# A change to a kernel

A Trainium2 kernel in raw Bass. Each change is traced through the code before it is run; then its result is given, and at the end why.

## The inputs

From the reference program:

~~~python
kernel_name = 'mk_lm_tower_d1_tok_ids1024_r4_0212c5'
~~~

The reference program's inputs, by name, type and shape:

~~~text
x: int32 [64, 128]
L0_tok_level_emb: float32 [32, 256]
L0_attn_Wq: float32 [256, 256]
L0_attn_Wkv: float32 [512, 256]
L0_attn_Wproj: float32 [256, 256]
L0_attn_bproj: float32 [256]
L0_ffn_gate_w: float32 [8, 256]
L0_ffn_gate_b: float32 [8]
L0_ffn_expert_w: float32 [8, 256, 256]
L0_ffn_expert_b: float32 [8, 256]
~~~

## The kernel

This version passes the check below. Parts that the changes do not touch are left out, as marked.

~~~python
from contextlib import ExitStack
import concourse.bass as bass
from concourse import mybir
F32, F32R, BF16 = mybir.dt.float32, mybir.dt.float32r, mybir.dt.bfloat16
I8, I16, I32 = mybir.dt.int8, mybir.dt.int16, mybir.dt.int32
ALU = mybir.AluOpType
ACT = mybir.ActivationFunctionType
AX = mybir.AxisListType
B, N, C = 64, 128, 256
L, H, D = 32, 16, 16
E, K = 8, 2
SCALE_EMB, EPS = 0.15, 1e-5
OPEN, CLOSE = (40, 91, 123), (41, 93, 125)
QF = 16.0
LB = 8
NBLK = L // LB
NT = 4
G = B // NT
# ... lines 19 to 29 stand in the diff
        def sb(name, shape, dt=F32):
            return ctx.enter_context(nc.sbuf_tensor(name, shape, dt))
        def sem(name):
            return ctx.enter_context(nc.semaphore(name))
# ... lines 34 to 40 left out
        lower = sb("lower", [128, E, E], BF16)
        ident = sb("ident", [128, 128], BF16)
        identF = sb("identF", [128, 128])
        is_low = sb("is_low", [24, 1])
# ... lines 45 to 53 left out
        mhalf = sb("mhalf", [128, 1])
# ... lines 55 to 60 left out
        w_b = {n: sb(f"w{n}_b", [128, KC, C], BF16) for n in "kqvp"}
        gw = sb("gw", [128, KC, E])
        gbB = sb("gbB", [128, E])
        gw2 = sb("gw2", [128, KC, 2, E], F32R)
        ebs = sb("ebs", [3 * E, C])
        eb3 = sb("eb3", [3 * E, C], F32R)
# ... lines 67 to 94 left out
        hbp = sb("hbp", [64, C], F32R)
# ... lines 96 to 106 left out
        z8 = sb("z8", [128, KC, NT * 128], I8)
        zq = sb("zq", [128, KC, NT * 128], BF16)
        st2 = sb("st2", [128, NT, 6])
        mv2 = sb("mv2", [128, NT, 2])
        nmean = sb("nmean", [128, NT])
        ve2 = sb("ve2", [128, NT])
        rs2 = sb("rs2", [128, NT])
        xc = [w_f["kq"[t // 2]][:, t % 2, :] for t in range(NT)]
# ... lines 115 to 117 left out
        lg = sb("lg", [128, NT, E])
        ntop = sb("ntop", [128, NT])
        lgm = sb("lgm", [128, NT, E])
        gt = sb("gt", [128, NT, E, E], BF16)
        eq = sb("eq", [128, NT, E, E], BF16)
        rank = sb("rank", [128, NT, E])
        exg = sb("exg", [128, NT, E])
        kept = sb("kept", [128, NT, E])
        gsum = sb("gsum", [128, NT])
        grec = sb("grec", [128, NT])
        gate = sb("gate", [128, NT, E])
        gate3 = sb("gate3", [128, NT, 3, E], F32R)
        gateT = sb("gateT", [3 * E, NT * 128], F32R)
        h1 = [w_f["kq"[t // 2]][:, t % 2, :] for t in range(NT)]
# ... lines 132 to 139 left out
        bank = [ctx.enter_context(nc.psum_tensor(f"bank{i}", [128, 512], F32)) for i in range(8)]
        ps_xqT = bank[0][:, 0:KC * L // 2].bitcast(BF16).rearrange("p (k l) -> p k l", k=KC)
        ps_qk = bank[1][:, 0:2 * KC * L].rearrange("p (w k l) -> p w k l", w=2, k=KC)
        ps_v = bank[2][:, 0:C]
        ps_levT = bank[3][:, 0:B // 2].bitcast(BF16)
        ps_cnt = bank[4][:, 0:G]
        ps_deep = bank[5][0:1, 0:1]
        ps_cntT = bank[6][:, 0:B]
        ps_s = bank[0][:, 0:H * LB].rearrange("p (h l) -> p h l", h=H)
# ... lines 149 to 159 stand in the diff
        gw_in, gb_in, eb_in = sem("gw_in"), sem("gb_in"), sem("eb_in")
        ew_in = [sem(f"ew_in{n}") for n in range(YT)]
        lev_out, levB_in = sem("lev_out"), sem("levB_in")
# ... lines 163 to 166 left out
        rs1_ready, ewl_ready, rs2_ready = sem("rs1_ready"), sem("ewl_ready"), sem("rs2_ready")
        hb_sum, hb_low = sem("hb_sum"), sem("hb_low")
# ... lines 169 to 176 left out
        lev8_ready, eb3_ready = sem("lev8_ready"), sem("eb3_ready")
        pick_ready, deep_ready = sem("pick_ready"), sem("deep_ready")
        sel_ready, gwl_ready = sem("sel_ready"), sem("gwl_ready")
        q_blk_ready, s8_ready, exl_ready = sem("q_blk_ready"), sem("s8_ready"), sem("exl_ready")
# ... lines 181 to 187 stand in the diff
        e_ready, own_ready, ewh_ready = sem("e_ready"), sem("own_ready"), sem("ewh_ready")
        hb_high, gwh_ready = sem("hb_high"), sem("gwh_ready")
        z8_ready, xh_ready, exg_ready = sem("z8_ready"), sem("xh_ready"), sem("exg_ready")
        gateT_ready, act_staged, h1_ready = sem("gateT_ready"), sem("act_staged"), sem("h1_ready")
        q8k8_ready, v8_ready = sem("q8k8_ready"), sem("v8_ready")
        centred = sem("centred")
# ... lines 194 to 196 left out
        s_ps, den_ps, z_ps, h1_ps, xnT_ps = (sem(n) for n in ("s_ps", "den_ps", "z_ps", "h1_ps", "xnT_ps"))
        lg_ps, gT_ps, bias_ps, y_ps, o_ps = (sem(n) for n in ("lg_ps", "gT_ps", "bias_ps", "y_ps", "o_ps"))
# ... lines 199 to 201 left out
        def by_act(n):
            g, q = divmod(n, PAIRS)
            return YT * g + q // 2 + LAG < SLOTS or q % 2 == 0
        def act_pairs(n):
            return sum(by_act(m) for m in range(n))
# ... lines 207 to 212 stand in the diff
        @block.sync
        def _(sp):
            sp.dma_start(tok[:, :], x).then_inc(tok_in, 16)
            for w in W_ORDER[0:2]:
                sp.dma_start(w_f[w][:, :, :], w_dram[w]).then_inc(w_in[w], 16)
            sp.dma_start(bp2[:, :], bproj.rearrange("(a c) -> a c", a=1).broadcast_to([64, C])).then_inc(bp_in, 16)
# ... lines 219 to 221 left out
            sp.dma_start(gbB[:, :], gb.rearrange("(a e) -> a e", a=1).broadcast_to([128, E])).then_inc(gb_in, 16)
            sp.dma_start(ebs[:, :], eb.rearrange("(a e) c -> a e c", a=1).broadcast_to([3, E, C])).then_inc(eb_in, 16)
# ... lines 224 to 228 left out
            for g in range(NT):
                sp.dma_start(levB[32 * g:32 * g + 32, :],
                             lev_dram[G * g:G * (g + 1), :].rearrange("(a j) n -> a (j n)", a=1)
                             .broadcast_to([32, G * N])).then_inc(levB_in, 16)
# ... lines 233 to 268 left out
            with sp.If(more > 0):
# ... lines 270 to 272 left out
                sp.wait_ge(dve_staged, DVE_FIRST + (NBLK - 1) * NT * PAIRS)
# ... lines 274 to 278 left out
        def _(pool):
# ... lines 280 to 283 left out
            p.memset(mhalf[:, :], -0.5).then_inc(pool_s, 1)
# ... lines 285 to 288 left out
            p.tensor_tensor(rs1[:, :], ve1[:, :], mhalf[0:L, :], ALU.pow).then_inc(rs1_ready, 1)
            pool.wait_ge(rs1_ready, 1)
            pool.wait_ge(bp_in, 16)
            p.tensor_tensor(hb[:, :], h0[:, :], bp2[:, :], ALU.add).then_inc(hb_sum, 1)
            pool.wait_ge(hb_high, 1)
            p.tensor_tensor(hbp[32:64, :], hb[32:64, :], hbp[32:64, :].bitcast(F32), ALU.subtract).then_inc(hb_low, 1)
            pool.wait_ge(hb_low, 1)
            def low_weights(n):
                pool.wait_ge(ewh_ready, n + 1)
                for k in range(KC):
                    p.tensor_tensor(ewl[:, n, k, :], ews[:, n % 2, k, :], ewh[:, n, k, :].bitcast(F32), ALU.subtract)\
                        .then_inc(ewl_ready, 1)
# ... lines 301 to 309 stand in the diff
            one_block(0)
            pool.wait_ge(deep_ready, 1)
            more = pool.value_load(deep[0:1, 0:1], min_val=0, max_val=B)
# ... lines 313 to 320 stand in the diff
            act.dma_start(emb2[:, :], emb.rearrange("(a l) c -> a l c", a=1).broadcast_to([2, L, C]))\
                .then_inc(emb_in, 16)
            def quantise(n):
                w = W_ORDER[n]
                act.wait_ge(w_in[w], 16)
                a.activation(w_8[w][:, :, :], w_f[w][:, :, :], ACT.Copy, scale=QF).then_inc(w8_ready, 1)
                act.wait_ge(w8_ready, n + 1)
                a.activation(w_b[w][:, :, :], w_8[w][:, :, :], ACT.Copy, scale=1 / QF).then_inc(wb_ready, 1)
            def high_weights(n):
                act.wait_ge(ew_in[n], 16)
                a.activation(ewh[:, n, :, :], ews[:, n % 2, :, :], ACT.Copy).then_inc(ewh_ready, 1)
# ... lines 332 to 335 left out
            a.activation(hbp[:, :], hb[:, :], ACT.Copy).then_inc(hb_high, 1)
            act.wait_ge(qk_ps, 1)
            a.activation(q8[:, :, :], ps_qk[:, 0], ACT.Copy, scale=QF).then_inc(q8k8_ready, 1)
            a.activation(k8[:, :, :], ps_qk[:, 1], ACT.Copy, scale=QF).then_inc(q8k8_ready, 1)
            act.wait_ge(q8k8_ready, 2)
            a.activation(kT4[:, :, :, :], k8[:, :, :].rearrange("p k (a l) -> p k a l", a=1)
                         .broadcast_to([128, KC, 4, L]), ACT.Copy, scale=1 / QF).then_inc(kT_ready, 1)
            act.wait_ge(v_ps, 1)
            a.activation(v8[:, :], ps_v, ACT.Copy, scale=QF).then_inc(v8_ready, 1)
            def one_block(blk):
                first = isinstance(blk, int)
                act.wait_ge(s8_ready, blk + 1)
                a.activation(ex[:, :, :], s8[0:L, :, :], ACT.Exp, scale=1 / QF).then_inc(e_ready, 1)
                a.activation(exh[:, :, :], s8[0:L, :, :], ACT.Exp, scale=1 / QF).then_inc(e_ready, 1)
                if first:
                    act.wait_ge(cntT_ps, 1)
                    a.activation(cnt16[:, :], ps_cntT[0:L, :], ACT.Copy, scale=1 / QF).then_inc(cnt16_ready, 1)
                for i in range(4):
                    own = s8[32 * i:32 * i + 32, :, :].rearrange("p (a b) l -> p a b l", a=H4)[:, :, i, :]
                    a.activation(ex_own[32 * i:32 * i + 32, :, :], own, ACT.Exp, scale=1 / QF).then_inc(own_ready, 1)
                if first:
                    high_weights(0)
                    quantise(3)
                if first:
                    act.wait_ge(gw_in, 16)
# ... lines 361 to 387 stand in the diff
                    for q in pairs:
                        if by_act(PAIRS * g + q):
                            act.wait_ge(o_ps, PAIRS * g + q + 1)
                            b0 = G * g + 2 * q
                            a.activation(stage[:, b0:b0 + 2, :].rearrange("p b c -> p (b c)"), ps_o[q % 2][:, :],
                                         ACT.Copy).then_inc(act_staged, 1)
                for s in range(SLOTS + LAG):
                    g, n = divmod(s - LAG, YT)
                    if s >= LAG:
                        move(g, range(2 * n, 2 * n + 2))
            one_block(0)
            act.wait_ge(deep_ready, 1)
            more = act.value_load(deep[0:1, 0:1], min_val=0, max_val=B)
# ... lines 401 to 408 stand in the diff
            done = [0, 0]
            def mark(ins, blk=None):
                done[blk is not None] += 1
                ins.then_inc(dve_s, 1)
                return done[1] if blk is not None else done[0]
            def need(n, blk=None):
                dve.wait_ge(dve_s, n if blk is None else done[0] + STEPS * blk + n)
            def flat(c, n):
                return col[:, 0:c].rearrange("p (c a) -> p c a", a=1).broadcast_to([128, c, n])
# ... lines 418 to 422 left out
            for n, (value, op) in enumerate(((127, ALU.bitwise_and), (31, ALU.bitwise_and), (63, ALU.bitwise_and),
# ... lines 424 to 436 left out
            v.tensor_scalar(ident[:, :], col[:, :], part_f[:, 0:1], None, ALU.is_equal).then_inc(ident_ready, 1)
# ... lines 438 to 481 left out
            def one_block(blk):
                done[1] = 0
                first = isinstance(blk, int)
                def step(ins):
                    return mark(ins, blk)
                def after(n):
                    need(n, blk)
# ... lines 489 to 530 left out
                if not first:
                    v.tensor_scalar(lev8[:, :], lev8[:, :], float(LB), None, ALU.add).then_inc(lev8_ready, 1)
                    v.tensor_scalar(lev32[:, :], lev32[:, :], float(-LB), None, ALU.add).then_inc(lev8_ready, 1)
                    dve.wait_ge(lev8_ready, 2 * blk + 0)
                v.tensor_scalar(sel[:, :, :], flat(LB, G)[0:64], lev32[0:64, :], None, ALU.is_equal).then_inc(sel_ready, 1)
                c = cntT[:, :].rearrange("p (g a j) -> p g a j", g=NT, a=1).broadcast_to([128, NT, LB, G])
                dve.wait_ge(own_ready, 4 * blk + 4)
                def probabilities(i):
# ... lines 539 to 542 left out
                    v.tensor_tensor(p16[i % 2][:, :, :, :], ps_den[i], own, ALU.mult).then_inc(p16_ready, 1)
                probabilities(0)
                for i in range(H4):
# ... lines 546 to 548 left out
                    v.tensor_tensor(pc[:, i], p16[i % 2][:, :, :, :], c, ALU.mult).then_inc(pc_ready, 1)
                def picks(quarters):
                    for i in quarters:
                        at = slice(i * G * N // 4, (i + 1) * G * N // 4)
                        v.tensor_scalar(pick[:, :, :].rearrange("p j n -> p (j n)")[:, at], levB[:, at], lev8[:, :], None,
                                        ALU.is_equal).then_inc(pick_ready, 1)
                if first:
                    v.tensor_tensor(lower[:, :, :], col[:, 0:E].rearrange("p (a f) -> p a f", a=1)
                                    .broadcast_to([128, E, E]), flat(E, E), ALU.is_lt)
                    dve.wait_ge(eb_in, 16)
# ... lines 559 to 637 stand in the diff
                    order = FIRST_ORDER if t == 0 else range(E)
                    if odd == 0:
                        dve.wait_ge(y_ps, SLOTS * blk + s + 1)
                    base = E * (NT * blk + t)
                    at, y, g = acc[t % 2][:, odd, :], y_bank(s)[:, odd * C:(odd + 1) * C], gate[:, t, e:e + 1]
                    if e == 0:
                        if t >= 2:
                            dve.wait_ge(res_ready, NT * blk + t - 1)
                        ins = v.tensor_scalar(at, y, g, None, ALU.mult)
                    elif e == 1:
                        dve.wait_ge(h1_ready, NT * blk + t + 1)
                        ins = v.scalar_tensor_tensor(at, y, g, h1[t], ALU.mult, ALU.add)
                    else:
                        dve.wait_ge(y_read, base + order.index(e - 2) + 1)
                        ins = v.scalar_tensor_tensor(at, y, g, at, ALU.mult, ALU.add)
                    ins.then_inc(y_read, 1)
                def result(t):
                    out3 = row3[t % 2]
                    dve.wait_ge(y_read, E * (NT * blk + t + 1))
                    v.tensor_tensor(res[:, :], acc[t % 2][:, 0, :], acc[t % 2][:, 1, :], ALU.add).then_inc(res_ready, 1)
                    dve.wait_ge(res_ready, NT * blk + t + 1)
                    if t >= 2:
                        dve.wait_ge(rows_in[t - 2], 16 * PARTS * (blk + 1))
                    v.tensor_copy(out3[:, 0, :], res[:, :]).then_inc(row_high, 1)
                    dve.wait_ge(row_high, NT * blk + t + 1)
                    v.tensor_tensor(rest[:, :], res[:, :], out3[:, 0, :], ALU.subtract).then_inc(rest_ready, 1)
                    dve.wait_ge(rest_ready, NT * blk + t + 1)
                    v.tensor_copy(out3[:, 1, :], rest[:, :]).then_inc(row_mid, 1)
                    dve.wait_ge(row_mid, NT * blk + t + 1)
                    v.tensor_tensor(out3[:, 2, :], rest[:, :], out3[:, 1, :], ALU.subtract).then_inc(row_low, 1)
                def move(g, pairs):
                    for q in pairs:
                        if first and by_act(PAIRS * g + q):
# ... lines 671 to 673 left out
                        at = stage[:, b0:b0 + 2, :].rearrange("p b c -> p (b c)")
                        if first:
# ... lines 676 to 689 stand in the diff
                        g, n = divmod(s - LAG, YT)
                        move(g, range(2 * n, 2 * n + 2))
# ... lines 692 to 698 stand in the diff
            with dve.If(more > 0):
                dve.wait_ge(stored, 16 * (STORES_PER_PASS + 1))
                with dve.Fori(1, NBLK) as blk:
                    one_block(blk)
                dve.wait_ge(res_ready, NT * NBLK)
            dve.wait_ge(res_ready, NT)
# ... lines 705 to 711 stand in the diff
            pe.wait_ge(ident_ready, 1)
            pe.wait_ge(xq_ready, 1)
            for k in range(KC):
                ins = nc.tensor.transpose(ps_xqT[:, k, :], xq[:, k * 128:(k + 1) * 128], ident[0:L, 0:L])
            ins.then_inc(xqT_ps, 1)
            pe.wait_ge(xqT_ready, 1)
            pe.wait_ge(wb_ready, 2)
            for i, w in enumerate("qk"):
                for m in range(KC):
                    for k in range(KC):
                        ins = mm(ps_qk[:, i, m, :], w_b[w][:, k, m * 128:(m + 1) * 128], xqT4[:, k, 0, :],
                                 start=(k == 0), stop=(k == KC - 1))
            ins.then_inc(qk_ps, 1)
            pe.wait_ge(wb_ready, 3)
            for k in range(KC):
                ins = mm(ps_v, xqT4[:, k, :, :].rearrange("p a l -> p (a l)"), w_b["v"][:, k, :],
                         start=(k == 0), stop=(k == KC - 1))
            ins.then_inc(v_ps, 1)
# ... lines 730 to 732 left out
            mm(ps_deep, deep_flag[:, :], ones[0:64, :], start=True, stop=True).then_inc(deep_ps, 1)
            def one_block(blk):
                first = isinstance(blk, int)
                if not first:
                    pe.wait_ge(dve_staged, NT * PAIRS * (blk - 1) + DVE_FIRST)
                if first:
                    pe.wait_ge(onehot_ready, 1)
                    for j in range(G):
                        ins = mm(ps_cnt[:, j:j + 1], onehot.rearrange("p g l j -> p (g l) j")[:, :, j], ones[:, :],
                                 start=True, stop=True)
                    ins.then_inc(cnt_ps, 1)
                if first:
                    pe.wait_ge(kT_ready, 1)
                for k in range(KC):
                    pe.wait_ge(q_blk_ready, KC * blk + k + 1)
                    ins = mm(ps_s[:, 8 * k:8 * k + 8, :], kT4[:, k, :, :].rearrange("p a l -> p (a l)"), q_blk[:, k],
# ... lines 749 to 758 stand in the diff
                mm(ps_sum, exh[:, :, :].rearrange("p h l -> p (h l)"), cnt16[:, :], start=True, stop=False)
                mm(ps_sum, exl[:, :, :].rearrange("p h l -> p (h l)"), cnt16[:, :], start=False, stop=True)\
                    .then_inc(sum_ps, 1)
                if first:
                    warm(4)
                if first:
                    pe.wait_ge(cntT_ready, 1)
                    pe.wait_ge(deep_ready, 1)
                for i in range(H4):
                    for part in range(PARTS):
                        if i == 0:
                            pe.wait_ge(rden_ready, PARTS * blk + part + 1)
                        ins = mm(ps_den[i], sel_h[:, 4 * i:4 * i + 4, :].rearrange("p a l -> p (a l)"),
                                 rden_x[:, part].rearrange("p l (g j) -> p g l j", g=NT),
                                 start=(part == 0), stop=(part == PARTS - 1))
                    ins.then_inc(den_ps, 1)
                for i in range(H4):
                    if first and i:
                        warm(1, bank[0])
                    pe.wait_ge(pc_ready, H4 * blk + i + 1)
                    if first:
                        pe.wait_ge(v_ready, i + 1)
                    at = 64 * (i % 2)
                    ins = mm(ps_z[i // 2][at:at + 64, :], v_blk[:, i].rearrange("p a d -> p (a d)"),
                             pc[:, i].rearrange("p g l j -> p (g l j)"), start=True, stop=True)
# ... lines 784 to 803 stand in the diff
                        ins = nc.tensor.transpose(ps_xnT[t][:, k, :], xn2[t][:, k * 128:(k + 1) * 128], identF[:, :])
                    ins.then_inc(xnT_ps, 1)
                def products(o, t, k, high, low, start, stop):
                    mm(o, xh[:, t, k, :], high, start=start, stop=False)
                    mm(o, xh[:, t, k, :], low, start=False, stop=False)
# ... lines 809 to 822 stand in the diff
                    if k == 0 and s >= 5:
                        read = E * NT * blk + 2 * (s - 4 if s < 8 else s - 2)
                        pe.wait_ge(y_read, read + 1 if s == 5 else read)
                    if first and t == 0:
                        pe.wait_ge(ewl_ready, KC * n + k + 1)
# ... lines 828 to 834 stand in the diff
                            if g == 0:
                                pe.wait_ge(pick_ready, 4 * (blk + 1))
                            pe.wait_ge(rows_in[g], 16 * PARTS * (blk + 1))
                        n = PAIRS * g + q
                        if n < 2:
                            pe.wait_ge(y_read, E * NT * blk + 2 * (n + 4))
                        else:
                            if not first:
                                pe.wait_ge(dve_staged, NT * PAIRS * (blk - 1) + DVE_FIRST + n - 1)
                            elif by_act(n - 2):
# ... lines 845 to 848 left out
                        for half in range(2):
                            j = 2 * q + half
                            ins = mm(ps_o[q % 2][:, half * C:(half + 1) * C],
# ... lines 852 to 888 stand in the diff
                with pe.Fori(1, NBLK) as blk:
                    one_block(blk)
                pe.wait_ge(dve_staged, NT * PAIRS * (NBLK - 1) + DVE_FIRST)
# ... lines 892 to 922 left out
~~~

## The check

Each version is built for the chip and then run in the instruction-level simulator with its race detector on. The run must end, and the outputs must be finite and agree with the reference within bounds. A version can fail by a data race, a semaphore race, a deadlock, NaN or inf, wrong values, a read of memory that it has not written, or a refusal by the build. The simulator fills memory that was never written with NaN and refuses most reads of bytes that still belong to an earlier tile.

## Change 1, to the kernel above

~~~diff
--- before.py
+++ after.py
@@ -19,11 +19,12 @@
 KC = C // 128
 H4 = H // 4
 PARTS = 3
-PAIR = NT // 2
+PARTIES = ((0,), (1, 2, 3))
+NP = len(PARTIES)
 PAIRS = G // 2
 YT = E // 2
 SLOTS = NT * YT
-LAG = 8
+LAG = 7
 def layer_kernel(nc, x, emb, wqT, wkT, wvT, wpT, bproj, gwT, gb, ew, eb, out, lev_dram):
     ctx = ExitStack()
     with ctx:
@@ -149,11 +150,11 @@
         ps_sum = bank[1][:, 0:B]
         ps_den = [bank[4 + i][:, :].rearrange("p (g l j) -> p g l j", g=NT, l=LB) for i in range(H4)]
         ps_z = [bank[2], bank[3]]
-        ps_h = [bank[0], bank[1]]
+        ps_h = [bank[b][:, C * half:C * half + C] for b, half in ((0, 0), (1, 0), (1, 1), (0, 1))]
         ps_xnT = [bank[4 + t][:, 0:C].rearrange("p (k r) -> p k r", k=KC) for t in range(NT)]
         ps_lg = bank[3][:, 0:NT * 2 * E].rearrange("p (t a e) -> p t a e", t=NT, a=2)
         ps_gT = bank[3][0:3 * E, :]
-        ps_y = [bank[i] for i in (4, 5, 2)]
+        ps_y = [bank[i] for i in (4, 2, 5)]
         ps_o = [bank[6], bank[7]]
         tok_in, emb_in, bp_in = sem("tok_in"), sem("emb_in"), sem("bp_in")
         w_in = {n: sem(f"w{n}_in") for n in "kqvp"}
@@ -181,7 +182,7 @@
         rden_ready, p16_ready, zq_ready = sem("rden_ready"), sem("p16_ready"), sem("zq_ready")
         pc_ready, ve2_ready, xn2_ready = sem("pc_ready"), sem("ve2_ready"), sem("xn2_ready")
         nmean_ready = sem("nmean_ready")
-        gate_ready, y_read = sem("gate_ready"), sem("y_read")
+        gate_ready, y_read, lg_read = sem("gate_ready"), sem("y_read"), sem("lg_read")
         top_ready, xl_ready, res_ready = sem("top_ready"), sem("xl_ready"), sem("res_ready")
         dve_staged = sem("dve_staged")
         w8_ready, wb_ready, cnt16_ready = sem("w8_ready"), sem("wb_ready"), sem("cnt16_ready")
@@ -207,6 +208,8 @@
         DVE_FIRST = NT * PAIRS - act_pairs(NT * PAIRS)
         STORES_PER_PASS = B // OUT_CHUNK
         FIRST_ORDER = (0, 2, 1, 3, 4, 5, 6, 7)
+        def party(t):
+            return int(t > 0)
         def y_bank(s):
             return (ps_y + ps_o)[s] if s < 5 else ps_y[(s - 5) % 3]
         block = ctx.enter_context(nc.Block())
@@ -301,9 +304,10 @@
             for n in range(YT - 1):
                 low_weights(n)
             def one_block(blk):
-                for i in range(PAIR):
-                    pool.wait_ge(ve2_ready, PAIR * blk + i + 1)
-                    p.tensor_tensor(rs2[:, 2 * i:2 * i + 2], ve2[:, 2 * i:2 * i + 2], mhalf[:, :].broadcast_to([128, 2]),
+                for i, ts in enumerate(PARTIES):
+                    n = len(ts)
+                    pool.wait_ge(ve2_ready, NP * blk + i + 1)
+                    p.tensor_tensor(rs2[:, ts[0]:ts[0] + n], ve2[:, ts[0]:ts[0] + n], mhalf[:, :].broadcast_to([128, n]),
                                     ALU.pow).then_inc(rs2_ready, 1)
                 if isinstance(blk, int):
                     low_weights(YT - 1)
@@ -313,8 +317,8 @@
             with pool.If(more > 0):
                 with pool.Fori(1, NBLK) as blk:
                     one_block(blk)
-                pool.wait_ge(rs2_ready, PAIR * NBLK)
-            pool.wait_ge(rs2_ready, PAIR)
+                pool.wait_ge(rs2_ready, NP * NBLK)
+            pool.wait_ge(rs2_ready, NP)
         @block.scalar
         def _(act):
             a = nc.scalar
@@ -361,27 +365,41 @@
                     a.activation(gw2[:, :, 0, :], gw[:, :, :], ACT.Copy).then_inc(gwh_ready, 1)
                     high_weights(1)
                     high_weights(2)
-                for k, cols in ((0, slice(0, 512)), (1, slice(0, 256)), (1, slice(256, 512))):
+                for k, cols in ((0, slice(0, 512)), (1, slice(0, 128)), (1, slice(128, 512))):
                     act.wait_ge(z_ps, KC * blk + k + 1)
                     a.activation(z8[:, k, cols], ps_z[k][:, cols], ACT.Copy, scale=1 / QF).then_inc(z8_ready, 1)
                 if first:
                     high_weights(YT - 1)
-                for t in range(NT):
-                    act.wait_ge(nmean_ready, PAIR * blk + t // 2 + 1)
-                    a.activation(xc[t], ps_h[t // 2][:, C * (t % 2):C * (t % 2) + C], ACT.Identity,
-                                 bias=nmean[:, t:t + 1]).then_inc(centred, 1)
-                for t in range(NT):
+                def centre(t):
+                    act.wait_ge(nmean_ready, NP * blk + party(t) + 1)
+                    a.activation(xc[t], ps_h[t], ACT.Identity, bias=nmean[:, t:t + 1]).then_inc(centred, 1)
+                def high_rows(t):
                     act.wait_ge(xnT_ps, NT * blk + t + 1)
                     a.activation(xh[:, t, :, :], ps_xnT[t], ACT.Copy).then_inc(xh_ready, 1)
-                act.wait_ge(top_ready, blk + 1)
-                a.activation(exg[:, :, :], lgm[:, :, :], ACT.Exp).then_inc(exg_ready, 1)
-                act.wait_ge(gT_ps, blk + 1)
-                for i in range(PAIR):
-                    a.activation(gateT[:, 256 * i:256 * i + 256], ps_gT[:, 256 * i:256 * i + 256], ACT.Copy)\
-                        .then_inc(gateT_ready, 1)
-                for t in range(NT):
-                    act.wait_ge(bias_ps, PAIR * blk + t // 2 + 1)
-                    a.activation(h1[t], ps_h[t // 2][:, C * (t % 2):C * (t % 2) + C], ACT.Copy).then_inc(h1_ready, 1)
+                def gate_exps(i):
+                    ts = slice(PARTIES[i][0], PARTIES[i][-1] + 1)
+                    act.wait_ge(top_ready, NP * blk + i + 1)
+                    a.activation(exg[:, ts, :], lgm[:, ts, :], ACT.Exp).then_inc(exg_ready, 1)
+                def gates(i):
+                    cols = slice(128 * PARTIES[i][0], 128 * PARTIES[i][-1] + 128)
+                    act.wait_ge(gT_ps, NP * blk + i + 1)
+                    a.activation(gateT[:, cols], ps_gT[:, cols], ACT.Copy).then_inc(gateT_ready, 1)
+                def attended(t):
+                    act.wait_ge(bias_ps, NP * blk + party(t) + 1)
+                    a.activation(h1[t], ps_h[t], ACT.Copy).then_inc(h1_ready, 1)
+                centre(0)
+                high_rows(0)
+                for t in PARTIES[1]:
+                    centre(t)
+                gate_exps(0)
+                for t in PARTIES[1]:
+                    high_rows(t)
+                gates(0)
+                attended(0)
+                gate_exps(1)
+                gates(1)
+                for t in PARTIES[1]:
+                    attended(t)
                 def move(g, pairs):
                     if not first:
                         return
@@ -401,8 +419,8 @@
             with act.If(more > 0):
                 with act.Fori(1, NBLK) as blk:
                     one_block(blk)
-                act.wait_ge(gateT_ready, PAIR * NBLK)
-            act.wait_ge(gateT_ready, PAIR)
+                act.wait_ge(gateT_ready, NP * NBLK)
+            act.wait_ge(gateT_ready, NP)
         @block.vector
         def _(dve):
             v = nc.vector
@@ -559,79 +577,99 @@
                     b1 = step(v.tensor_copy(eb3[:, :], ebs[:, :]))
                     dve.wait_ge(levB_in, 16 * NT)
                 picks(range(0, 1))
-                for i in range(PAIR):
+                for i, cols in enumerate((slice(0, 128), slice(128, 512))):
                     dve.wait_ge(z8_ready, 3 * blk + i + 2)
-                    v.tensor_scalar(zq[:, :, 256 * i:256 * i + 256], z8[:, :, 256 * i:256 * i + 256], 1 / QF, None,
-                                    ALU.mult).then_inc(zq_ready, 1)
+                    v.tensor_scalar(zq[:, :, cols], z8[:, :, cols], 1 / QF, None, ALU.mult).then_inc(zq_ready, 1)
                 if first:
                     dve.wait_ge(gwh_ready, 1)
                     v.tensor_tensor(gw2[:, :, 1, :], gw[:, :, :], gw2[:, :, 0, :].bitcast(F32), ALU.subtract).then_inc(gwl_ready, 1)
-                def norm_stats(i):
-                    dve.wait_ge(h1_ps, PAIR * blk + i + 1)
-                    for t in (2 * i, 2 * i + 1):
-                        n = step(v.bn_stats(st2[:, t], ps_h[i][:, C * (t % 2):C * (t % 2) + C]))
+                def norm_stats(t):
+                    dve.wait_ge(h1_ps, 3 * blk + (1, 2, 2, 3)[t])
+                    return step(v.bn_stats(st2[:, t], ps_h[t]))
+                def norm_mean(i, n):
                     after(n)
                     if not first:
                         v.memset(tick[0:1, 0:1], 0.0)
-                    for t in (2 * i, 2 * i + 1):
+                    for t in PARTIES[i]:
                         n = step(v.bn_aggr(mv2[:, t], st2[:, t]))
-                    after(n)
-                    v.tensor_scalar(ve2[:, 2 * i:2 * i + 2], mv2[:, 2 * i:2 * i + 2, 1], EPS, None, ALU.add)\
-                        .then_inc(ve2_ready, 1)
-                    v.tensor_scalar(nmean[:, 2 * i:2 * i + 2], mv2[:, 2 * i:2 * i + 2, 0], -1.0, None, ALU.mult)\
-                        .then_inc(nmean_ready, 1)
+                    return n
+                def norm_eps(i, n):
+                    ts = slice(PARTIES[i][0], PARTIES[i][-1] + 1)
+                    after(n)
+                    v.tensor_scalar(ve2[:, ts], mv2[:, ts, 1], EPS, None, ALU.add).then_inc(ve2_ready, 1)
+                    v.tensor_scalar(nmean[:, ts], mv2[:, ts, 0], -1.0, None, ALU.mult).then_inc(nmean_ready, 1)
                 def norm(t):
-                    if t % 2 == 0:
-                        dve.wait_ge(rs2_ready, PAIR * blk + t // 2 + 1)
+                    dve.wait_ge(rs2_ready, NP * blk + party(t) + 1)
                     dve.wait_ge(centred, NT * blk + t + 1)
                     v.tensor_scalar(xn2[t], xc[t], rs2[:, t:t + 1], None, ALU.mult).then_inc(xn2_ready, 1)
-                norm_stats(0)
-                norm_stats(1)
-                norm(0)
-                norm(1)
-                if first:
-                    after(b1)
-                    b2 = step(v.scalar_tensor_tensor(ebs[:, :], eb3[:, :].bitcast(F32), -2.0, ebs[:, :], ALU.mult, ALU.add))
-                norm(2)
-                norm(3)
-                for t in range(NT):
+                def low_rows(t):
                     dve.wait_ge(xh_ready, NT * blk + t + 1)
                     v.tensor_tensor(xl[:, t, :, :], ps_xnT[t], xh[:, t, :, :].bitcast(F32), ALU.subtract)\
                         .then_inc(xl_ready, 1)
-                if first:
-                    after(b2)
-                    v.scalar_tensor_tensor(eb3[:, :], ebs[:, :], is_low[:, :], eb3[:, :].bitcast(F32),
-                                           ALU.mult, ALU.add).then_inc(eb3_ready, 1)
-                if first:
-                    dve.wait_ge(gb_in, 16)
-                dve.wait_ge(lg_ps, blk + 1)
-                after(step(v.tensor_tensor(lg[:, :, :], ps_lg[:, :, 1], gbB[:, :].rearrange("p (a e) -> p a e", a=1)
-                                           .broadcast_to([128, NT, E]), ALU.add)))
-                after(step(v.tensor_tensor(lg[:, :, :], ps_lg[:, :, 0], lg[:, :, :], ALU.add)))
-                f = lg[:, :, :].rearrange("p t (a f) -> p t a f", a=1).broadcast_to([128, NT, E, E])
-                e = lg[:, :, :].rearrange("p t (e a) -> p t e a", a=1).broadcast_to([128, NT, E, E])
-                tied = step(v.tensor_tensor(eq[:, :, :, :], f, e, ALU.is_equal))
-                v.tensor_tensor(gt[:, :, :, :], f, e, ALU.is_gt)
-                top = step(v.tensor_reduce(ntop[:, :], lg[:, :, :], axis=AX.X, op=ALU.max, negate=True))
-                after(tied)
-                tied = step(v.tensor_tensor(eq[:, :, :, :], eq[:, :, :, :], lower[:, :, :].rearrange("p (a e) f -> p a e f", a=1)
-                                            .broadcast_to([128, NT, E, E]), ALU.mult))
-                after(top)
-                v.tensor_tensor(lgm[:, :, :], lg[:, :, :], ntop[:, :].rearrange("p (t a) -> p t a", a=1)
-                                .broadcast_to([128, NT, E]), ALU.add).then_inc(top_ready, 1)
-                after(tied)
-                after(step(v.tensor_tensor(gt[:, :, :, :], gt[:, :, :, :], eq[:, :, :, :], ALU.add)))
-                after(step(v.tensor_reduce(rank[:, :, :], gt[:, :, :, :], axis=AX.X, op=ALU.add)))
-                dve.wait_ge(exg_ready, blk + 1)
-                after(step(v.scalar_tensor_tensor(kept[:, :, :], rank[:, :, :], K - 0.5, exg[:, :, :], ALU.is_lt, ALU.mult)))
-                after(step(v.tensor_reduce(gsum[:, :], kept[:, :, :], axis=AX.X, op=ALU.add)))
-                after(step(v.reciprocal(grec[:, :], gsum[:, :])))
-                over = grec[:, :].rearrange("p (t a) -> p t a", a=1).broadcast_to([128, NT, E])
-                v.tensor_tensor(gate[:, :, :], kept[:, :, :], over, ALU.mult)
-                v.tensor_tensor(gate3[:, :, 0, :], kept[:, :, :], over, ALU.mult)
-                after(step(v.tensor_tensor(gate3[:, :, 1, :], kept[:, :, :], over, ALU.mult)))
-                v.tensor_tensor(gate3[:, :, 2, :], gate[:, :, :], gate3[:, :, 0, :].bitcast(F32), ALU.subtract)\
-                    .then_inc(gate_ready, 1)
+                def low_logits(i):
+                    ts, m = slice(PARTIES[i][0], PARTIES[i][-1] + 1), len(PARTIES[i])
+                    if first and i == 0:
+                        dve.wait_ge(gb_in, 16)
+                    dve.wait_ge(lg_ps, NP * blk + i + 1)
+                    return step(v.tensor_tensor(lg[:, ts, :], ps_lg[:, ts, 1], gbB[:, :].rearrange("p (a e) -> p a e", a=1)
+                                                .broadcast_to([128, m, E]), ALU.add))
+                def all_logits(i, n):
+                    ts = slice(PARTIES[i][0], PARTIES[i][-1] + 1)
+                    after(n)
+                    v.tensor_tensor(lg[:, ts, :], ps_lg[:, ts, 0], lg[:, ts, :], ALU.add).then_inc(lg_read, 1)
+                def compared(i):
+                    ts, m = slice(PARTIES[i][0], PARTIES[i][-1] + 1), len(PARTIES[i])
+                    dve.wait_ge(lg_read, NP * blk + i + 1)
+                    f = lg[:, ts, :].rearrange("p t (a f) -> p t a f", a=1).broadcast_to([128, m, E, E])
+                    e = lg[:, ts, :].rearrange("p t (e a) -> p t e a", a=1).broadcast_to([128, m, E, E])
+                    tie = step(v.tensor_tensor(eq[:, ts, :, :], f, e, ALU.is_equal))
+                    v.tensor_tensor(gt[:, ts, :, :], f, e, ALU.is_gt)
+                    return tie, step(v.tensor_reduce(ntop[:, ts], lg[:, ts, :], axis=AX.X, op=ALU.max, negate=True))
+                def tied(i, n):
+                    ts, m = slice(PARTIES[i][0], PARTIES[i][-1] + 1), len(PARTIES[i])
+                    after(n)
+                    return step(v.tensor_tensor(eq[:, ts, :, :], eq[:, ts, :, :], lower[:, :, :]
+                                                .rearrange("p (a e) f -> p a e f", a=1).broadcast_to([128, m, E, E]),
+                                                ALU.mult))
+                def less_top(i, n):
+                    ts, m = slice(PARTIES[i][0], PARTIES[i][-1] + 1), len(PARTIES[i])
+                    after(n)
+                    v.tensor_tensor(lgm[:, ts, :], lg[:, ts, :], ntop[:, ts].rearrange("p (t a) -> p t a", a=1)
+                                    .broadcast_to([128, m, E]), ALU.add).then_inc(top_ready, 1)
+                def beaten(i, n):
+                    ts = slice(PARTIES[i][0], PARTIES[i][-1] + 1)
+                    after(n)
+                    return step(v.tensor_tensor(gt[:, ts, :, :], gt[:, ts, :, :], eq[:, ts, :, :], ALU.add))
+                def ranked(i, n):
+                    ts = slice(PARTIES[i][0], PARTIES[i][-1] + 1)
+                    after(n)
+                    return step(v.tensor_reduce(rank[:, ts, :], gt[:, ts, :, :], axis=AX.X, op=ALU.add))
+                def keep(i, n):
+                    ts = slice(PARTIES[i][0], PARTIES[i][-1] + 1)
+                    after(n)
+                    dve.wait_ge(exg_ready, NP * blk + i + 1)
+                    return step(v.scalar_tensor_tensor(kept[:, ts, :], rank[:, ts, :], K - 0.5, exg[:, ts, :],
+                                                       ALU.is_lt, ALU.mult))
+                def total(i, n):
+                    ts = slice(PARTIES[i][0], PARTIES[i][-1] + 1)
+                    after(n)
+                    return step(v.tensor_reduce(gsum[:, ts], kept[:, ts, :], axis=AX.X, op=ALU.add))
+                def inverse(i, n):
+                    ts = slice(PARTIES[i][0], PARTIES[i][-1] + 1)
+                    after(n)
+                    return step(v.reciprocal(grec[:, ts], gsum[:, ts]))
+                def high_gates(i, n):
+                    ts, m = slice(PARTIES[i][0], PARTIES[i][-1] + 1), len(PARTIES[i])
+                    after(n)
+                    over = grec[:, ts].rearrange("p (t a) -> p t a", a=1).broadcast_to([128, m, E])
+                    v.tensor_tensor(gate[:, ts, :], kept[:, ts, :], over, ALU.mult)
+                    v.tensor_tensor(gate3[:, ts, 0, :], kept[:, ts, :], over, ALU.mult)
+                    return step(v.tensor_tensor(gate3[:, ts, 1, :], kept[:, ts, :], over, ALU.mult))
+                def low_gates(i, n):
+                    ts = slice(PARTIES[i][0], PARTIES[i][-1] + 1)
+                    after(n)
+                    v.tensor_tensor(gate3[:, ts, 2, :], gate[:, ts, :], gate3[:, ts, 0, :].bitcast(F32), ALU.subtract)\
+                        .then_inc(gate_ready, 1)
                 def combine(t, e):
                     n, odd = divmod(e, 2)
                     s = YT * t + n
@@ -676,14 +714,62 @@
                             v.tensor_copy(at, ps_o[q % 2][:, :]).then_inc(dve_staged, 1)
                         else:
                             v.tensor_tensor(at, at, ps_o[q % 2][:, :], ALU.add).then_inc(dve_staged, 1)
-                for s in range(SLOTS + LAG):
+                norm_eps(0, norm_mean(0, norm_stats(0)))
+                norm_stats(1)
+                norm_stats(2)
+                norm(0)
+                n = norm_mean(1, norm_stats(3))
+                low_rows(0)
+                norm_eps(1, n)
+                if first:
+                    after(b1)
+                    b2 = step(v.scalar_tensor_tensor(ebs[:, :], eb3[:, :].bitcast(F32), -2.0, ebs[:, :], ALU.mult, ALU.add))
+                n = low_logits(0)
+                norm(1)
+                all_logits(0, n)
+                if first:
+                    after(b2)
+                    v.scalar_tensor_tensor(eb3[:, :], ebs[:, :], is_low[:, :], eb3[:, :].bitcast(F32),
+                                           ALU.mult, ALU.add).then_inc(eb3_ready, 1)
+                tie, top = compared(0)
+                norm(2)
+                tie = tied(0, tie)
+                less_top(0, top)
+                norm(3)
+                n = ranked(0, beaten(0, tie))
+                low_rows(1)
+                n = keep(0, n)
+                low_rows(2)
+                n = inverse(0, total(0, n))
+                low_rows(3)
+                low_gates(0, high_gates(0, n))
+                combine(0, 0)
+                n = low_logits(1)
+                combine(0, 2)
+                all_logits(1, n)
+                picks(range(1, 3))
+                tie, top = compared(1)
+                combine(0, 1)
+                tie = tied(1, tie)
+                less_top(1, top)
+                combine(0, 3)
+                n = beaten(1, tie)
+                picks(range(3, 4))
+                n = ranked(1, n)
+                combine(0, 4)
+                n = keep(1, n)
+                combine(0, 5)
+                n = inverse(1, total(1, n))
+                combine(0, 6)
+                n = high_gates(1, n)
+                combine(0, 7)
+                low_gates(1, n)
+                result(0)
+                for s in range(YT, SLOTS + LAG):
                     if s < SLOTS:
                         t, n = divmod(s, YT)
-                        order = FIRST_ORDER if t == 0 else range(E)
-                        combine(t, order[2 * n])
-                        if s == 0:
-                            picks(range(1, 4))
-                        combine(t, order[2 * n + 1])
+                        combine(t, 2 * n)
+                        combine(t, 2 * n + 1)
                         if n == YT - 1:
                             result(t)
                     if s >= LAG:
@@ -692,7 +778,7 @@
                 assert done[1] == STEPS + (2 if first else 0), done
                 if first:
                     done[0] += 2
-            STEPS = 25
+            STEPS = 34
             one_block(0)
             dve.wait_ge(deep_ready, 1)
             more = dve.value_load(deep[0:1, 0:1], min_val=0, max_val=B)
@@ -705,7 +791,7 @@
         @block.tensor
         def _(pe):
             mm = nc.tensor.matmul
-            WARM = 3
+            WARM = 2
             def warm(n, b=bank[7]):
                 for _ in range(n):
                     mm(b[:, :], ident[:, :], warm_up[:, :], start=True, stop=True)
@@ -749,10 +835,11 @@
                              start=True, stop=True)
                 ins.then_inc(s_ps, 1)
                 if first:
-                    warm(1)
+                    warm(2)
                     pe.wait_ge(cnt_ready, 1)
                     mm(ps_cntT, rep[:, :, :].rearrange("p a l -> p (a l)"), cnt[:, :, :].rearrange("p g j -> p (g j)"),
                        start=True, stop=True).then_inc(cntT_ps, 1)
+                    warm(1)
                 pe.wait_ge(exl_ready, blk + 1)
                 if first:
                     pe.wait_ge(cnt16_ready, 1)
@@ -784,20 +871,22 @@
                     if i % 2:
                         ins.then_inc(z_ps, 1)
                 w = sel[:, :, :].rearrange("p l j -> p (l j)")
-                for i in range(PAIR):
-                    pe.wait_ge(zq_ready, PAIR * blk + i + 1)
-                    if i == 0:
-                        pe.wait_ge(sel_ready, blk + 1)
-                    if i == 0 and first:
-                        pe.wait_ge(wb_ready, 4)
-                        pe.wait_ge(hb_low, 1)
-                    for t in (2 * i, 2 * i + 1):
-                        o = ps_h[i][:, C * (t % 2):C * (t % 2) + C]
-                        for k in range(KC):
-                            mm(o, zq[:, k, t * 128:(t + 1) * 128], w_b["p"][:, k, :], start=(t % 2 == 0 and k == 0),
-                               stop=False, skip_group_check=True)
-                        ins = mm(o, w, hbp[:, :], start=False, stop=True, skip_group_check=True)
-                    ins.then_inc(h1_ps, 1)
+                pe.wait_ge(sel_ready, blk + 1)
+                if first:
+                    pe.wait_ge(wb_ready, 4)
+                    pe.wait_ge(hb_low, 1)
+                for t in range(NT):
+                    if t < 2:
+                        pe.wait_ge(zq_ready, 2 * blk + t + 1)
+                    if t == 3:
+                        pe.wait_ge(nmean_ready, NP * blk + 1)
+                        pe.wait_ge(centred, NT * blk + 1)
+                    for k in range(KC):
+                        mm(ps_h[t], zq[:, k, t * 128:(t + 1) * 128], w_b["p"][:, k, :], start=(t < 2 and k == 0),
+                           stop=False, skip_group_check=True)
+                    ins = mm(ps_h[t], w, hbp[:, :], start=False, stop=True, skip_group_check=True)
+                    if t != 1:
+                        ins.then_inc(h1_ps, 1)
                 def transposed(t):
                     pe.wait_ge(xn2_ready, NT * blk + t + 1)
                     for k in range(KC):
@@ -809,14 +898,16 @@
                     return mm(o, xl[:, t, k, :], high, start=False, stop=stop)
                 def logits(t):
                     pe.wait_ge(xl_ready, NT * blk + t + 1)
-                    if first and t == 0:
+                    if t == 0 and first:
                         pe.wait_ge(gwl_ready, 1)
+                    elif t == 1:
+                        pe.wait_ge(lg_read, NP * blk + 1)
                     for k in range(KC):
                         for x in (xh, xl):
                             ins = mm(ps_lg[:, t].rearrange("p a e -> p (a e)"), x[:, t, k, :],
                                      gw2[:, k].rearrange("p a e -> p (a e)"), start=(k == 0 and x is xh),
                                      stop=(k == KC - 1 and x is xl))
-                    if t == NT - 1:
+                    if t in (PARTIES[0][-1], PARTIES[1][-1]):
                         ins.then_inc(lg_ps, 1)
                 def expert_pair(s, k):
                     t, n = divmod(s, YT)
@@ -828,7 +919,6 @@
                     ins = products(y_bank(s)[:, :], t, k, ewh[:, n, k, :], ewl[:, n, k, :], k == 0, k == KC - 1)
                     if k == KC - 1:
                         ins.then_inc(y_ps, 1)
-                GATED = 2
                 def expand(g, pairs):
                     for q in pairs:
                         if q == 0:
@@ -852,37 +942,55 @@
                                      pick[at:at + PARTS * LB, j, :], rows[at:at + PARTS * LB, j, :],
                                      start=True, stop=True)
                         ins.then_inc(o_ps, 1)
+                def gate_transposed(i):
+                    pe.wait_ge(gate_ready, NP * blk + i + 1)
+                    if i == 0:
+                        pe.wait_ge(lg_read, NP * (blk + 1))
+                    for t in PARTIES[i]:
+                        ins = nc.tensor.transpose(ps_gT[:, 128 * t:128 * t + 128],
+                                                  gate3[:, t].rearrange("p a e -> p (a e)").bitcast(F32), identF[:, :])
+                    ins.then_inc(gT_ps, 1)
+                def gated_bias(i):
+                    pe.wait_ge(gateT_ready, NP * blk + i + 1)
+                    if i == 0 and first:
+                        pe.wait_ge(eb3_ready, 1)
+                    if i == 1:
+                        pe.wait_ge(h1_ready, NT * blk + 1)
+                    for t in PARTIES[i]:
+                        ins = mm(ps_h[t], gateT[:, 128 * t:128 * t + 128], eb3[:, :], start=False, stop=True,
+                                 skip_group_check=True)
+                    ins.then_inc(bias_ps, 1)
                 if first:
                     warm(4)
-                for t in range(NT):
-                    transposed(t)
-                if first:
-                    warm(WARM, bank[2])
-                for t in range(NT):
+                transposed(0)
+                if first:
+                    warm(2)
+                logits(0)
+                expert_pair(0, 0)
+                transposed(1)
+                transposed(2)
+                expert_pair(0, 1)
+                transposed(3)
+                for t in PARTIES[1]:
                     logits(t)
-                for s in range(SLOTS + LAG):
+                for s in range(1, SLOTS + LAG):
                     if s < SLOTS:
+                        if s == 1:
+                            gate_transposed(0)
                         expert_pair(s, 0)
-                        if s == GATED + 1:
-                            if first:
-                                pe.wait_ge(eb3_ready, 1)
-                            for t in range(NT):
-                                pe.wait_ge(gateT_ready, PAIR * blk + t // 2 + 1)
-                                ins = mm(ps_h[t // 2][:, C * (t % 2):C * (t % 2) + C], gateT[:, 128 * t:128 * t + 128],
-                                         eb3[:, :], start=False, stop=True, skip_group_check=True)
-                                if t % 2:
-                                    ins.then_inc(bias_ps, 1)
-                        expert_pair(s, 1)
-                        if s == GATED:
-                            pe.wait_ge(gate_ready, blk + 1)
-                            for t in range(NT):
-                                ins = nc.tensor.transpose(ps_gT[:, 128 * t:128 * t + 128],
-                                                          gate3[:, t].rearrange("p a e -> p (a e)").bitcast(F32),
-                                                          identF[:, :])
-                            ins.then_inc(gT_ps, 1)
+                        if s == 1:
+                            gated_bias(0)
+                        if s == 6:
+                            gated_bias(1)
+                        if s < LAG:
+                            expert_pair(s, 1)
+                        if s == 5:
+                            gate_transposed(1)
                     if s >= LAG:
                         g, n = divmod(s - LAG, YT)
                         expand(g, range(2 * n, 2 * n + 2))
+                        if s < SLOTS:
+                            expert_pair(s, 1)
             one_block(0)
             more = pe.value_load(deep[0:1, 0:1], min_val=0, max_val=B)
             with pe.If(more > 0):
~~~

### Trace

1. The diff, hunk by hunk.
- Constants: `PAIR` becomes `PARTIES = ((0,), (1, 2, 3))`, `NP = 2`; `LAG` 8 to 7.
- PSUM: `ps_h` is bank 0 low, bank 1 low, bank 1 high, bank 0 high; `ps_y` is banks 4, 2, 5.
- New semaphore `lg_read`; new helper `party`.
- Pool: `rs2` from `ve2`, 1 then 3 columns.
- ACT: `z8` columns cut at 128; `centre`, `high_rows`, `gate_exps`, `gates`, `attended` reordered by party; final `gateT_ready` waits.
- DVE: `zq` split, norm and gating as helpers by party, the first tile's `combine` calls interleaved by hand, `STEPS` 34.
- PE: warm-ups; `ps_h` groups with new waits; `logits` gated on `lg_read`; `gate_transposed` and `gated_bias` placed at s = 1, 5, 6; `expert_pair(s, 1)` moved after `expand` for s >= 7.

2. Bank starts for `ps_h`. Could one group's start clear another's partial sum? Start is `t < 2 and k == 0`: t = 0 clears bank 0, t = 1 clears bank 1. Tiles 2 and 3 find clear bits in the other half of the bank and overwrite, then add, as the Trainium skill's PSUM page describes for disjoint columns. No later start falls in banks 0 or 1 during these groups. Sound.

3. Does PE write bank 0 (t = 3) while it is being read? `pe.wait_ge(nmean_ready, NP * blk + 1)` comes after `bn_stats` of tile 0, since `norm_mean` and `norm_eps` both wait through `after(n)`. `pe.wait_ge(centred, NT * blk + 1)` covers ACT's read of `ps_h[0]`. Bank 1 has no reader until `h1_ps` reaches 2, incremented after t = 2. The counts run 1, 2, 3 for t = 0, 2, 3, matching `(1, 2, 2, 3)[t]`.

4. The splits. `zq` for i = 0 waits `z8_ready` 2 (k = 0 whole, k = 1 columns 0:128); i = 1 waits 3. PE waits `zq_ready` 1 for t = 0 and 2 for t = 1, so tiles 1 to 3 are covered. `rs2` for party 1 takes columns 1:4 with a mhalf broadcast of 3, inside its shape. These agree.

5. Does `STEPS = 34` match the builder's assert? Old count 25: four stats, four aggregates, 11 gating steps, leaving 6 elsewhere. New: 8 norm steps, and per party low_logits 1, compared 2, tied 1, beaten 1, ranked 1, keep 1, total 1, inverse 1, high_gates 1, which is 10, twice 20. 6 + 8 + 20 = 34. The extra two of the first pass are b1 and b2. The assert holds.

6. Banks 4 to 7 after the transposes. `expert_pair(0, 0)` writes bank 4 after `logits(0)`, which waited `xl_ready` 1; `low_rows(0)` itself waited `xh_ready` 1, so both readers are done. Slots 1 to 4 use banks 2, 5, 6, 7, after `logits(3)` and `xl_ready` 4. No reader remains there.

7. Bank 3 holds `ps_lg` and `ps_gT`. `logits(1)` waits `lg_read` 1, after DVE's reads of tile 0. `gate_transposed(0)` writes the same bank over the logits, so it carries
`if i == 0: pe.wait_ge(lg_read, NP * (blk + 1))`,
which is 2 in block 0. The collision is excluded, but who raises `lg_read` to 2? Only `all_logits(1, n)`.

8. Early progress in block 0. DVE: norm_eps(0), stats 1 and 2, norm(0), then stats(3), which needs `h1_ps` 3; PE needs only `nmean_ready` 1 and `centred` 1, both available. `low_rows(0)` needs `xh_ready` 1 from ACT's second helper, fed by `transposed(0)`. ACT's `centre(1..3)` needs `nmean_ready` 2 from `norm_eps(1)`, next on DVE. `low_logits(0)` needs `lg_ps` 1, given by `logits(0)`. `norm(1)`, `all_logits(0)`, `norm(2)`, `less_top(0)` and `norm(3)` follow. ACT passes `gate_exps(0)` at `top_ready` 1 and does `high_rows(1..3)`; DVE's `low_rows(1..3)` and `keep(0)` are fed. `low_gates(0)` raises `gate_ready` to 1.

9. PE at this point has done `expert_pair(0, 0)` and `expert_pair(0, 1)`, so `y_ps` = 1, and then `logits(1..3)`, with `lg_read` = 1 met, so `lg_ps` = 2. Next is the loop `for s in range(1, SLOTS + LAG)`, whose first trip begins
`if s == 1: gate_transposed(0)`
ahead of `expert_pair(s, 0)`. `gate_ready` 1 is met; then it waits `lg_read` >= 2.

10. DVE from the same point runs `combine(0, 0)`: s = 0, wait `y_ps` >= 1, met. `low_logits(1)`: `lg_ps` >= 2, met. Then `combine(0, 2)`: `n, odd = divmod(2, 2)` gives n = 1, odd = 0, s = 1, so
`dve.wait_ge(y_ps, SLOTS * blk + s + 1)` is a wait for 2. Only after it stands `all_logits(1, n)`.

11. Can `y_ps` reach 2 otherwise? It is incremented in `expert_pair` at `k == KC - 1` only, and the second increment belongs to `expert_pair(1, 1)`, behind `gate_transposed(0)` on PE's in-order stream of waits. Can `lg_read` reach 2 otherwise? No other instruction increments it. PE holds at `lg_read` 1 of 2, DVE at `y_ps` 1 of 2. ACT holds in `gates(0)` for `gT_ps` 1, also behind PE. The cycle is closed.

12. Does timing matter? No: PE's LDWEIGHTS pull-ahead cannot complete the slot 1 matmuls, since the Trainium skill's tensor engine page keeps MATMULs in program order. The cycle occurs in block 0 for any data.

13. Remaining places. `gated_bias(0)` writes bank 0 after `gateT_ready` 1, which follows ACT's centring; `gated_bias(1)` waits `h1_ready` 1 so ACT's read of bank 0 is over. Its `eb3_ready` wait is fed early. None of these is reached.

14. Weighing: the bank sharing in steps 2, 3, 6 and 7 is ordered, and the step count fits. The one fault found is certain on every schedule: DVE asks for slot 1's product before reading the last logits, while PE asks for that read before computing slot 1. The forecast is a deadlock in the first block.

Verdict before the run: it deadlocks (chance of passing: 3 in 100).

### Result

The version deadlocked.

~~~text
DeadlockException: Deadlock detected!
simulate(): machine quiescent with 25 timeline(s) still parked — deadlock:
  core 0 I-1594: parked on SemWait { wait: SyncWait { sync_type: semaphore, id: 166, ant_name: Some("lg_read"), wait_mode: sem_ge_imm, wait_value: Some(2), wait_reg: None }, receive_overhead_ns: 29 }
  core 0 I-2280: parked on SemWait { wait: SyncWait { sync_type: semaphore, id: 96, ant_name: Some("barrier_Pool_Activation_PE_DVE_SP_gather"), wait_mode: sem_ge_imm, wait_value: Some(4), wait_reg: None }, receive_overhead_ns: 8 }
  core 0 I-349: parked on SemWait { wait: SyncWait { sync_type: semaphore, id: 202, ant_name: Some("gT_ps"), wait_mode: sem_ge_imm, wait_value: Some(1), wait_reg: None }, receive_overhead_ns: 8 }
[cut]
~~~

## Trying a fix

Steps 9 to 11 found this fault. I-1594, parked on `lg_read` for 2, is PE in `gate_transposed(0)`; `gT_ps` 1 is ACT's wait in `gates(0)`. `all_logits(1, n)` must raise `lg_read` before DVE asks for slot 1, keeping PE's bank 3 guard intact.

~~~diff
--- before.py
+++ after.py
@@ -746,6 +746,6 @@
                 combine(0, 0)
                 n = low_logits(1)
+                all_logits(1, n)
                 combine(0, 2)
-                all_logits(1, n)
                 picks(range(1, 3))
                 tie, top = compared(1)
~~~

`all_logits(1, n)` then needs only DVE's own `low_logits(1)`, so `lg_read` reaches 2, PE transposes the first gates and computes slot 1, and `combine(0, 2)` gets `y_ps` 2. No count changes, and the order of `y_read` increments stays. `combine(0, 1)` needs `h1_ready` 1, which follows from `gated_bias(0)`. The remaining risk is a race or a wait in the later slots or left-out lines that the deadlock hid. Chance of passing: 86 in 100.

The patched version passed the check.

The run confirms that the deadlock is gone and that the later slots pass the simulator; the patched version was not run on a chip. The patch cures the fault and drops no wait. It gives up `combine(0, 2)` as filler between `low_logits(1)` and `all_logits(1, n)`. The tensor queue could be mended instead, with both `gate_transposed(0)` and `gated_bias(0)` placed after `expert_pair(1, 1)`; that was not run.

## Why change 1 failed

The deciding rule comes from the code: a queue must not wait for a product whose producer stands behind a wait that only a later instruction of the same queue satisfies. Before the change, the vector queue read all the logits before its first `combine`, and the tensor queue waited for `gate_ready` only after both halves of slot 2, so neither order could close a cycle. A chip executing these waits would hang too, though that was not run.

The trace in hindsight. Steps 9 to 11 decided it, and the run bears them out. Step 5's recount holds, where the 6 is a remainder that stands for left-out lines. In step 13 the `eb3_ready` wait belongs to `gated_bias(0)`, not to `gated_bias(1)`. The deadlock says nothing on the later accesses in that step. The patched version keeps those lines unchanged, so their ordering did satisfy the simulator. The trace named no second fault, and the run of the patched version showed none.

To carry over. When work of two stages is interleaved by hand in one queue, find for each wait the instruction on the other queue that raises the count it needs. Here that means turning each `combine(t, e)` into its slot and `y_ps` value. Then check that this producer is not queued behind a wait which the waiting queue satisfies only later.
